# A change to a kernel

A Trainium2 kernel in raw Bass. Each change is traced through the code before it is run; then its result is given, and at the end why.

## The inputs

From the reference program:

~~~python
kernel_name = 'mk_gnn_preln_d1_gnn_r64_02fad3'
_drawn_inputs = setup_inputs
def setup_inputs(seed: int=0):
    np.random.seed(seed)
    _w = jnp.asarray
    def _rec_inputs():
        import jax
        import jax.numpy as jnp
        _gk = jax.random.key(seed)
        x = -0.000929 + 1 * jax.random.normal(jax.random.fold_in(_gk, 1), (100000, 32), jnp.float32)
        src = jax.random.randint(jax.random.fold_in(_gk, 2), (25000,), 0, 100000, jnp.int32)
        dst = jax.random.randint(jax.random.fold_in(_gk, 3), (25000,), 0, 100000, jnp.int32)
        _o = jnp.argsort(dst, stable=True)
        src = src[_o]
        dst = dst[_o]
        edge_attr_4 = 0.00086875 + 0.999764 * jax.random.normal(jax.random.fold_in(_gk, 11), (25000, 4), jnp.float32)
        edge_attr_8 = jax.random.uniform(jax.random.fold_in(_gk, 12), (25000, 8), jnp.float32, 0.0, 1)
        return (x, src, dst, edge_attr_4, edge_attr_8)
    x, src, dst, edge_attr_4, edge_attr_8 = _rec_inputs()
    def _L0_gnn_setup():
        import jax, jax.numpy as jnp
        import numpy as np
        N = 512
        E = 8192
        MUL = 8
        NB = 8
        HR = 64
        NTP = 4 * MUL * MUL
        AVG_NEI = 16.0
        INV_SQRT3 = 1.0 / np.sqrt(3.0)
        ALPHA = 1.0 / np.sqrt(2.0 * MUL)
        key = jax.random.key(seed)
        ks = jax.random.split(key, 12)
        h = jax.random.normal(ks[0], (N, 4 * MUL), jnp.float32)
        edge_index = jax.random.randint(ks[1], (2, E), 0, N)
        edge_sh = jax.random.normal(ks[2], (E, 4), jnp.float32)
        edge_radial = jax.random.uniform(ks[3], (E, NB), jnp.float32)
        def lin(k, fi, fo):
            return (jax.random.normal(k, (fi, fo), jnp.float32) / np.sqrt(fi)).astype(jnp.float32)
        W1 = lin(ks[4], NB, HR)
        b1 = jnp.zeros((HR,), jnp.float32)
        W2 = lin(ks[5], HR, HR)
        b2 = jnp.zeros((HR,), jnp.float32)
        W3 = lin(ks[6], HR, NTP)
        b3 = jnp.zeros((NTP,), jnp.float32)
        Ws = jax.random.normal(ks[7], (MUL, MUL), jnp.float32)
        Wv = jax.random.normal(ks[8], (MUL, MUL), jnp.float32)
        return dict(h=h, edge_index=edge_index, edge_sh=edge_sh, edge_radial=edge_radial, n_atoms=N, W1=W1, b1=b1, W2=W2, b2=b2, W3=W3, b3=b3, Ws=Ws, Wv=Wv)
    _L0_gnn_all = _L0_gnn_setup()
    _L0_gnn_in = {k: v for k, v in _L0_gnn_all.items() if k in ('W1', 'b1', 'W2', 'b2', 'W3', 'b3', 'Ws', 'Wv')}
    del _L0_gnn_all
    return {'x': x, 'src': src, 'dst': dst, 'edge_attr_4': edge_attr_4, 'edge_attr_8': edge_attr_8, 'L0_gnn_W1': _L0_gnn_in['W1'], 'L0_gnn_b1': _L0_gnn_in['b1'], 'L0_gnn_W2': _L0_gnn_in['W2'], 'L0_gnn_b2': _L0_gnn_in['b2'], 'L0_gnn_W3': _L0_gnn_in['W3'], 'L0_gnn_b3': _L0_gnn_in['b3'], 'L0_gnn_Ws': _L0_gnn_in['Ws'], 'L0_gnn_Wv': _L0_gnn_in['Wv']}
def setup_inputs(seed=0):
    import zlib
    import numpy as np
    out = dict(_drawn_inputs(seed))
    spreads = {'L0_gnn_b1': (0.0, 0.8), 'L0_gnn_b2': (0.0, 2.0), 'L0_gnn_b3': (0.0, 2.0)}
    factors = {'edge_attr_4': 3.787,
     'edge_attr_8': 8.0,
     'L0_gnn_W1': 4.731,
     'L0_gnn_W2': 4.337,
     'L0_gnn_W3': 3.972,
     'L0_gnn_Ws': 8.0,
     'L0_gnn_Wv': 6.018}
    for name, (base, spread) in spreads.items():
        noise = np.random.default_rng([zlib.crc32(name.encode()), seed]).standard_normal(out[name].shape)
        drawn = base * np.exp(spread * noise) if base else spread * noise
        out[name] = jnp.asarray(drawn.astype(out[name].dtype))
    for name, factor in factors.items():
        out[name] = (out[name] * factor).astype(out[name].dtype)
    return out
~~~

## The kernel

This version passes the check below. Parts that the changes do not touch are left out, as marked.

~~~python
import numpy as np
import concourse.bass as bass
from concourse import mybir
from contextlib import ExitStack
def gnn_layer(nc, x, src, dst, edge_sh, edge_radial, W1, b1, W2, b2, W3, b3, Ws, Wv, out):
    f32, bf16, i32 = mybir.dt.float32, mybir.dt.bfloat16, mybir.dt.int32
    ALU = mybir.AluOpType
    ACT = mybir.ActivationFunctionType
    X = mybir.AxisListType.X
    ds = bass.ds
    P = 128
    N, D = x.shape
    E = src.shape[0]
    MUL = Ws.shape[0]
    NB, HR = W1.shape
    NTP = W3.shape[1]
    EPS = 1e-5
    SCALE = float(1.0 / np.sqrt(2.0 * MUL) / np.sqrt(16.0))
    INV_SQRT3 = float(1.0 / np.sqrt(3.0))
    SELF = float(1.0 / np.sqrt(MUL))
    R = 16
    FULL = N // (P * R)
    CH = [(c * P * R, P, R) for c in range(FULL)]
# ... lines 24 to 28 left out
    NCH = len(CH)
    XS = 8
    DBODY = 8
    DLOOP = FULL // DBODY
    T = E // P
    TAIL = E - T * P
    UT, BT = 8, 4
    NU = T // UT
    NQ = 2 * NU + 1
    assert T + 1 == NU * UT + BT and TAIL > 0
    EARLY = NU // 2
    assert EARLY * 4 == FULL
    GT, GL, GA = 10, 7, 164
    GF = EARLY * GT
    LATE = NU // 2 - 1
    assert 0 <= GF + GL * LATE - (T + 1) <= 1
    DR = D + 1
    BW = BT * P
    NS = 4
    er_main = edge_radial[0:T * P, :].rearrange("(p t) k -> p (t k)", p=P)
    sh_main = edge_sh[0:T * P, :].rearrange("(p t) k -> p (t k)", p=P)
    dst_main = dst[0:T * P].rearrange("(p t) -> p t", p=P)
    src_main = src[0:T * P].rearrange("(p t) -> p t", p=P)
    src_tail = src[T * P:E].rearrange("(n a) -> n a", a=1)
    ctx = ExitStack()
    with ctx:
        def sb(name, shape, dt=f32):
            return ctx.enter_context(nc.sbuf_tensor(name, shape, dt))
        def sem(name):
            return ctx.enter_context(nc.semaphore(name))
        ident = sb("ident", [P, P])
        center = sb("center", [P, P])
        ones_g = sb("ones_g", [P, 4])
        wself = sb("wself", [P, P])
        wself32 = sb("wself32", [D, D])
        w1big = sb("w1big", [P, 4, P])
        w2blk = sb("w2blk", [P, P])
        w3blk = sb("w3blk", [P, 2 * NTP])
        b1col = sb("b1col", [P, 1])
        b2col = sb("b2col", [P, 1])
        epscol = sb("epscol", [P, 1])
        table_warm = sb("table_warm", [P, 1])
# ... lines 71 to 91 left out
        src_all = sb("src_all", [P, T + 1], i32)
        xg = sb("xg", [P, (T + 2) * D])
        gsum = sb("gsum", [P, GT])
        gc = sb("gc", [P, GT * D])
        gsq = sb("gsq", [P, GT * D])
        gvar = sb("gvar", [P, GT])
        gstd = sb("gstd", [P, GT])
        grstd = sb("grstd", [P, GT])
        h_all = sb("h_all", [P, (T + 2) * D])
        sh_all = sb("sh_all", [P, (T + 1) * 4])
        dst_i = sb("dst_i", [P, T + 1], i32)
        dst_f = sb("dst_f", [P, T + 1])
        er = [sb(f"er{i}", [P, P]) for i in range(3)]
        erT = sb("erT", [P, P])
        x1 = sb("x1", [P, 4 * P])
        x2 = sb("x2", [P, 2, 4 * P])
        coef = sb("coef", [P, 2, UT, 6 * MUL])
        dotp = sb("dotp", [P, UT * 3 * MUL])
        prod = sb("prod", [P, BT, 6 * 64])
        red = sb("red", [P, BT, 4, MUL])
# ... lines 112 to 126 left out
        ps = ctx.enter_context(nc.psum_tensor("ps", [P, 8 * 512], f32))
        def bank(b, n=1):
            return ps[:, b * 512:(b + n) * 512]
# ... lines 130 to 134 left out
        psMLP = bank(7)
        psER = bank(6)[:, 0:P]
        psDT = bank(4)
        psSUM = bank(5)[:, 0:BT * DR]
        names = """selfw_zero zeroed w_loaded selfw_loaded selfw_scaled selfw_placed pool_const dve_const b3_split b3_placed
            spare_stored landed dst_pad dst_loaded dst_cast sh_loaded
            xsum_done xc_done xT_ready xT_copied xc_ready rs_done v_ready y_ready std_done rstd_done y_used o_done
            gsum_done gc_done gsq_done gvar_done gstd_done grstd_done h_done
            erT_ready erT_copied l1_ready x1_done l2_ready x2_done
            dot_done coef_done tp_ready prod_done red_done outer_done msg_done
            dcol_done dT_ready sq_done eq_done first_done idxf_done idx_done
            sum_ready sums_done scattered scattered_last idxc_done carry_done late_landed erlast_loaded dve_zero b3_scaled""".split()
        s = {n: sem(n) for n in names}
        x_loaded = [sem(f"x_loaded{i}") for i in range(XS)]
        stored = [sem(f"stored{i}") for i in range(XS)]
        src_loaded, src_pad, srclast_loaded = sem("src_loaded"), sem("src_pad"), sem("srclast_loaded")
        gathered = [sem(f"gathered{i}") for i in range(2)]
        gathered_late = [sem(f"gathered_late{i}") for i in range(LATE)]
        er_loaded = [sem(f"er_loaded{i}") for i in range(2)]
        def rows(ap, c, base):
            _, p, r = CH[min(base, NCH - 1)]
            r0 = c * (P * R) if base < FULL else CH[base][0]
            return ap[ds(r0, p * r), :].rearrange("(p r) d -> p (r d)", p=p), p, r * D
        def late_tiles(j):
            return range(GF + j * GL, min(GF + (j + 1) * GL, T + 1))
        block = ctx.enter_context(nc.Block())
        @block.sync
        def _(sp):
            def load_er(u, slot):
                sp.dma_start(er[slot][:, 0:UT * NB], er_main[:, ds(u * UT * NB, UT * NB)])\
                  .then_inc(er_loaded[slot], 16)
            def load_x(c, base):
                if base >= XS:
                    sp.wait_ge(s["o_done"], c - XS + 1)
                v, p, n = rows(x, c, base)
                sp.dma_start(xin[0:p, base % XS, 0:n], v).then_inc(x_loaded[base % XS], 16)
            def store(c, base):
                sp.wait_ge(s["o_done"], c + 1)
                v, p, n = rows(out, c, base)
                sp.dma_start(v, oc[0:p, base % XS, 0:n]).then_inc(stored[base % XS], 16)
            lt = T - NU * UT
            sp.dma_start(src_all[:, 0:T], src_main).then_inc(src_loaded, 16)
            for c in range(2):
                load_x(c, c)
            sp.wait_ge(s["selfw_zero"], 1)
            sp.dma_start(wself32[0:MUL, 0:MUL], Ws).then_inc(s["selfw_loaded"], 16)
            for i in range(3):
                with nc.allow_non_contiguous_dma(reason="64 weights"):
                    sp.dma_start(wself32[MUL + i:D:3, MUL + i:D:3], Wv).then_inc(s["selfw_loaded"], 16)
            for c in range(2, 4):
# ... lines 185 to 189 left out
            for k in range(4):
                sp.wait_ge(s["xT_ready"], k + 1)
                load_x(k + 4, k + 4)
                if k == 0:
                    for h in range(2):
                        sp.dma_start(b3f[:, h * NTP:(h + 1) * NTP], b3.rearrange("(a n) -> a n", a=1)).then_inc(s["w_loaded"], 16)
                        sp.dma_start(w3blk[h * HR:(h + 1) * HR, h * NTP:(h + 1) * NTP], W3).then_inc(s["w_loaded"], 16)
                if k == 1:
                    for h in range(2):
                        sp.dma_start(w2blk[h * HR:(h + 1) * HR, h * HR:(h + 1) * HR], W2).then_inc(s["w_loaded"], 16)
                        sp.dma_start(b1col[h * HR:(h + 1) * HR, :], b1.rearrange("(n a) -> n a", a=1)).then_inc(s["w_loaded"], 16)
                        sp.dma_start(b2col[h * HR:(h + 1) * HR, :], b2.rearrange("(n a) -> n a", a=1)).then_inc(s["w_loaded"], 16)
                if k == 2:
                    sp.dma_start(dst_i[:, 0:T], dst_main).then_inc(s["dst_loaded"], 16)
                    sp.dma_start(sh_all[:, 0:T * 4], sh_main).then_inc(s["sh_loaded"], 16)
                for t in (2 * k, 2 * k + 1):
                    sp.dma_start(w1big[t * NB:(t + 1) * NB, t // 2, (t % 2) * HR:(t % 2 + 1) * HR], W1)\
                      .then_inc(s["w_loaded"], 16)
            load_er(0, 0)
            load_er(1, 1)
            sp.dma_start(er[2][:, 0:lt * NB], er_main[:, NU * UT * NB:T * NB]).then_inc(s["erlast_loaded"], 16)
            sp.dma_start(er[2][0:TAIL, lt * NB:(lt + 1) * NB], edge_radial[T * P:E, :]).then_inc(s["erlast_loaded"], 16)
            sp.dma_start(sh_all[0:TAIL, T * 4:T * 4 + 4], edge_sh[T * P:E, :]).then_inc(s["sh_loaded"], 16)
            sp.wait_ge(src_pad, 1)
            sp.dma_start(src_all[0:TAIL, T:T + 1], src_tail).then_inc(srclast_loaded, 16)
            sp.wait_ge(s["dst_pad"], 1)
            sp.dma_start(dst_i[0:TAIL, T:T + 1], dst[T * P:E].rearrange("(n a) -> n a", a=1)).then_inc(s["dst_loaded"], 16)
            sp.dma_start(out[N:N + BT * P, :].rearrange("(p r) d -> p (r d)", p=P), spare0[:, :]).then_inc(s["spare_stored"], 16)
            def node_pass(i, first):
                for k in range(DBODY):
                    c = i * DBODY + k
                    base = k if first else k + DBODY
                    if base >= XS:
                        store(c - XS, base - XS)
                        load_x(c, base)
            node_pass(0, True)
            with sp.Fori(1, DLOOP - 1) as i:
                node_pass(i, False)
            for k in range(DBODY):
                c = (DLOOP - 1) * DBODY + k
                store(c - XS, c - XS)
                load_x(c, c)
            for c in range(FULL, NCH):
                store(c - XS, c - XS)
                load_x(c, c)
            for c in range(NCH - XS, NCH):
                store(c, c)
            for v in range(LATE):
                sp.wait_ge(gathered_late[v], 16 * len(late_tiles(v)))
                sp.nop(nofuse=True).then_inc(s["late_landed"], 1)
                for h in range(2):
                    sp.wait_ge(s["erT_ready"], 2 * v + h + 1)
                    load_er(2 * v + 2 + h, h)
        @block.gpsimd
        def _(pool):
            pool.memset(ident[:, :], 0.0).then_inc(s["pool_const"], 1)
            pool.wait_ge(s["pool_const"], 1)
            pool.affine_select(out=ident[:, :], in_=ident[:, :], compare_op=ALU.not_equal, fill=1.0, base=0,
                               pattern=[[-1, P]], channel_multiplier=1).then_inc(s["pool_const"], 1)
            pool.iota(rank_w[:, :], pattern=[[1, 1]], base=(127 + 63) << 23, channel_multiplier=-(1 << 23))\
                .then_inc(s["pool_const"], 1)
            pool.iota(trash_i[:, :], pattern=[[P, BT]], base=N, channel_multiplier=1).then_inc(s["pool_const"], 1)
            pool.iota(dst_i[:, T:T + 1], pattern=[[1, 1]], base=N + (BT - 1) * P, channel_multiplier=1)\
                .then_inc(s["dst_pad"], 1)
            def gather(t):
                if t == T:
                    pool.wait_ge(srclast_loaded, 16)
                signal = gathered[t // GT % 2] if t < GF else gathered_late[(t - GF) // GL]
                pool.indirect_dma_start(xg[:, t * D:(t + 1) * D], None, x,
                                        bass.IndirectOffsetOnAxis(ap=src_all[:, t:t + 1], axis=0)).then_inc(signal, 16)
            pool.wait_ge(src_loaded, 16)
            for n in range(EARLY):
                if n >= 2:
                    pool.wait_ge(s["gsum_done"], n - 1)
                for t in range(n * GT, (n + 1) * GT):
                    gather(t)
            for t in range(GF, GA):
                gather(t)
            def scatter(q, k):
                def tile(a, signal):
                    pool.indirect_dma_start(out, bass.IndirectOffsetOnAxis(ap=idx_i[:, k % NS, a:a + 1], axis=0),
                                            sums[:, k % NS, a * DR:a * DR + D], None, compute_op=ALU.add)\
                        .then_inc(signal, 16)
                pool.wait_ge(s["idx_done"], q + 1)
                if k != 0:
                    pool.wait_ge(s["scattered"], q * 16 * (BT - 1))
                tile(BT - 1, s["scattered"])
                if k != 0:
                    pool.wait_ge(s["scattered_last"], q * 16)
                pool.nop(nofuse=True).then_inc(s["landed"], 1)
                for a in range(BT - 2, 0, -1):
                    tile(a, s["scattered"])
                tile(0, s["scattered_last"])
            for k in range(XS):
                pool.wait_ge(stored[k], 16 * len(range(k, NCH, XS)))
            pool.wait_ge(s["spare_stored"], 16)
            for q in range(NQ):
                if GA + q <= T:
                    gather(GA + q)
                scatter(q, q)
            pool.wait_ge(s["scattered"], NQ * 16 * (BT - 1))
            pool.wait_ge(s["scattered_last"], NQ * 16)
        @block.scalar
        def _(act):
            def copy_xT(c, base):
                _, p, r = CH[base]
                n = r // 4 * P if base >= FULL else R * D
                act.wait_ge(s["xT_ready"], c + 1)
                if base >= 4:
                    act.wait_ge(s["xc_ready"], c - 3)
                act.activation(xTs[:, base // 2 % 2, 0:n], psXT[0][:, 0:n], ACT.Copy).then_inc(s["xT_copied"], 2)
            def relu_square(c, base):
                _, p, r = CH[base]
# ... lines 303 to 322 left out
            def feat_square(n, w):
                act.wait_ge(s["gc_done"], n + 1)
                act.activation(gsq[:, 0:w * D], gc[:, 0:w * D], ACT.Square).then_inc(s["gsq_done"], 1)
            def feat_std(n, w):
                act.wait_ge(s["gvar_done"], n + 1)
                act.activation(gstd[:, 0:w], gvar[:, 0:w], ACT.Sqrt, bias=epscol[:, :], scale=1.0 / D)\
                   .then_inc(s["gstd_done"], 1)
            act.wait_ge(s["dve_const"], 1)
            act.activation(table_warm[:, :], epscol[:, :], ACT.Sqrt)
            def mlp_in(u, k):
                act.wait_ge(s["erT_ready"], u + 1)
                if k > 0:
                    act.wait_ge(s["l1_ready"], u)
                act.activation(erT[:, :], psER if k > 0 else psMLP[:, 0:P], ACT.Copy).then_inc(s["erT_copied"], 1)
            def mlp_one(u, k, w=4 * P):
                act.wait_ge(s["l1_ready"], u + 1)
                if k > 0:
                    act.wait_ge(s["l2_ready"], u)
                act.activation(x1[:, 0:w], psMLP[:, 0:w], ACT.Silu, bias=b1col[:, :]).then_inc(s["x1_done"], 1)
            def mlp_two(u, k, w=4 * P):
                act.wait_ge(s["l2_ready"], u + 1)
                if k > 1:
                    act.wait_ge(s["tp_ready"], 2 * u - 2)
                act.activation(x2[:, k % 2, 0:w], psMLP[:, 0:w], ACT.Silu, bias=b2col[:, :]).then_inc(s["x2_done"], 1)
            def dst_col(q, k):
                if k >= NS:
                    act.wait_ge(s["sq_done"], q - NS + 2)
                act.activation(dcol[:, k % NS, :], dst_f[:, ds(q * BT, BT)], ACT.Copy).then_inc(s["dcol_done"], 1)
            def node_step(c, base, i):
                if base < NCH and base % 2 == 0:
# ... lines 353 to 379 left out
            def copy_sums(q, k):
                act.wait_ge(s["sum_ready"], q + 1)
                if k >= NS:
                    act.wait_ge(s["landed"], q - NS + 2)
                act.activation(sums[:, k % NS, :], psSUM, ACT.Copy).then_inc(s["sums_done"], 1)
            def dst_square(q, k):
                act.wait_ge(s["dT_ready"], q + 1)
# ... lines 387 to 395 left out
            def dst_equal(q, k):
                act.wait_ge(s["sq_done"], q + 1)
                if k >= 2:
                    act.wait_ge(s["sum_ready"], q - 1)
                if k >= NS:
                    act.wait_ge(s["idx_done"], q - NS + 1)
# ... lines 402 to 412 left out
                m.then_inc(s["eq_done"], 1)
            act.wait_ge(s["w_loaded"], 16 * (2 + 8 + UT))
            mlp_one(0, 0)
            mlp_in(1, 1)
# ... lines 417 to 420 left out
            mlp_two(1, 1)
            def edge_pass(v, first, last):
                n = EARLY + v
                for h in range(2):
                    u, k = 2 * v + h, (h if first else h + 4)
                    q, kq = 2 * u, 2 * k
                    end = last and h == 1
                    if not end:
                        mlp_in(u + 2, k + 2)
                    if not (first and h == 0):
                        copy_sums(q - 1, kq - 1)
                    dst_square(q + 1, kq + 1)
                    if h == 0:
                        feat_std(n - 1, GT if first else GL)
                    if not end:
                        mlp_one(u + 2, k + 2, 2 * P if last else 4 * P)
                        dst_col(q + 3, kq + 3)
                    dst_equal(q + 1, kq + 1)
                    if h == 1 and not last:
                        feat_square(n, GL)
                    copy_sums(q, kq)
                    dst_square(q + 2, kq + 2)
                    if not end:
                        mlp_two(u + 2, k + 2, 2 * P if last else 4 * P)
                        dst_col(q + 4, kq + 4)
                    dst_equal(q + 2, kq + 2)
# ... lines 447 to 453 left out
        def _(pe):
# ... lines 455 to 471 left out
            def loaded_count(c, base):
                if isinstance(c, int):
                    return 16 * (c // XS + 1)
                return loop["i"] * (16 * DBODY // XS) + 16 * ((base - DBODY) // XS + 1)
# ... lines 476 to 483 left out
            def products(c, base):
                _, p, r = CH[base]
                pe.wait_ge(s["rs_done"], c + 1)
                if base >= 1:
                    pe.wait_ge(s["std_done"], c)
                if base >= 2:
                    pe.wait_ge(s["y_used"], c - 1)
                for g in range(r // 4):
                    m = pe.matmul(psV[base % 2][0:p, 4 * g:4 * g + 4], sqT[:, base % 2, g * P:g * P + p], ones_g[:, :],
                                  start=True, stop=True)
                m.then_inc(s["v_ready"], 1)
                for g in range(r // 4):
                    m = pe.matmul(psY[base % 2][0:p, g * P:(g + 1) * P], rT[:, base % 2, g * P:g * P + p], wself[:, :],
                                  start=True, stop=True)
                m.then_inc(s["y_ready"], 1)
            def er_turn(u, k, slot, loads):
                if slot < 2:
                    pe.wait_ge(er_loaded[slot], 16 * loads)
                else:
                    pe.wait_ge(s["erlast_loaded"], 32)
                if k > 0:
                    pe.wait_ge(s["erT_copied"], u)
                if k == 0:
                    pe.transpose(psMLP[:, 0:P], er[slot][:, :], ident[:, :]).then_inc(s["erT_ready"], 1)
                    return
                if k == 1:
                    pe.wait_ge(s["std_done"], NCH)
                pe.transpose(psER, er[slot][:, :], ident[:, :]).then_inc(s["erT_ready"], 1)
            def layer1(u, k, pairs=4):
                pe.wait_ge(s["erT_copied"], u + 1)
                if k > 0:
                    pe.wait_ge(s["x2_done"], u)
                for j in range(pairs):
                    m = pe.matmul(psMLP[:, j * P:(j + 1) * P], w1big[:, j, :], erT[:, :], start=True, stop=True)
                m.then_inc(s["l1_ready"], 1)
            def layer2(u, k, pairs=4):
                pe.wait_ge(s["x1_done"], u + 1)
                pe.matmul(psMLP[:, 0:pairs * P], w2blk[:, :], x1[:, 0:pairs * P], start=True, stop=True)\
                  .then_inc(s["l2_ready"], 1)
            def layer3(q, k, u):
                pe.wait_ge(s["x2_done"], u + 1)
                if k >= 2:
                    pe.wait_ge(s["prod_done"], q - 1)
                else:
                    pe.wait_ge(s["rs_done"], NCH)
                    pe.wait_ge(s["xT_copied"], NCH)
                for h in range(2):
                    j = 2 * (k % 2) + h
                    o = psTP[k % 2][:, h * 2 * NTP:(h + 1) * 2 * NTP]
                    pe.matmul(o, x2[:, k // 2 % 2, j * P:(j + 1) * P], w3blk[:, :], start=True, stop=False)
                    m = pe.matmul(o, ones3[:, :], b3rows[:, :], start=False, stop=True)
                m.then_inc(s["tp_ready"], 1)
            def dst_rows(q, k):
                pe.wait_ge(s["dcol_done"], q + 1)
                if k >= 1:
                    pe.wait_ge(s["sq_done"], q)
                else:
                    pe.wait_ge(s["y_used"], NCH - 1)
                for b in range(BT):
                    m = pe.transpose(psDT[:, b * P:(b + 1) * P], dcol[:, k % NS, b:b + 1].to_broadcast([P, P]), ident[:, :])
                m.then_inc(s["dT_ready"], 1)
            def node_step(c, base):
# ... lines 546 to 548 left out
                    centre(c - 1, base - 1)
                if 2 <= base <= NCH + 1:
                    if base == 2:
                        pe.wait_ge(s["selfw_placed"], 64)
                    products(c - 2, base - 2)
                if base == 6:
                    er_turn(0, 0, 0, 1)
                if base == 7:
                    pe.wait_ge(s["w_loaded"], 16 * (2 + 8 + UT))
                    layer1(0, 0)
            pe.wait_ge(s["pool_const"], 2)
            pe.wait_ge(s["dve_const"], 2)
            for k in range(DBODY):
                node_step(k, k)
            with pe.Fori(1, DLOOP) as i:
                loop["i"] = i
                for k in range(DBODY):
# ... lines 566 to 568 left out
            def sum_batch(q, k):
                pe.wait_ge(s["msg_done"], q + 1)
                pe.wait_ge(s["eq_done"], q + 1)
                if k >= 1:
                    pe.wait_ge(s["sums_done"], q)
                for a in range(BT):
                    for b in [a] + list(range(a)):
                        o, n = b * BW + (a - b) * P, (DR if b == a else D)
                        m = pe.matmul(psSUM[:, a * DR:a * DR + n], eq[:, k % 2, o:o + P], msg[:, k % 2, b, 0:n],
                                      start=(b == a), stop=(b == a - 1 and (a < BT - 1 or k == 0) or a == 0))
                if k >= 1:
                    pe.wait_ge(s["carry_done"], q)
                    a = BT - 1
                    m = pe.matmul(psSUM[:, a * DR:a * DR + D], ceq[:, k % 2, :], carry[:, (k - 1) % 2, :],
                                  start=False, stop=True)
                m.then_inc(s["sum_ready"], 1)
            er_turn(1, 1, 1, 1)
            layer2(0, 0)
            dst_rows(0, 0)
            pe.wait_ge(s["b3_placed"], 32)
            layer3(0, 0, 0)
            layer1(1, 1)
            layer2(1, 1)
            def edge_pass(v, first, last):
                for h in range(2):
                    u, k = 2 * v + h, (h if first else h + 4)
                    q, kq = 2 * u, 2 * k
                    end = last and h == 1
                    layer3(q + 1, kq + 1, u)
                    dst_rows(q + 1, kq + 1)
                    if not end:
                        er_turn(u + 2, k + 2, 2 if last else h, v + 2)
                    if not (first and h == 0):
                        sum_batch(q - 1, kq - 1)
                    if not end:
                        layer1(u + 2, k + 2, 2 if last else 4)
                    layer3(q + 2, kq + 2, u + 1)
                    dst_rows(q + 2, kq + 2)
                    sum_batch(q, kq)
                    if not end:
                        layer2(u + 2, k + 2, 2 if last else 4)
            edge_pass(0, True, False)
            with pe.Fori(1, NU // 2 - 1) as v:
                edge_pass(v, False, False)
            edge_pass(NU // 2 - 1, False, True)
            sum_batch(NQ - 2, NQ - 2)
            sum_batch(NQ - 1, NQ - 1)
        @block.vector
        def _(dve):
            dve.memset(onecol[:, :], 1.0)
            dve.memset(epscol[:, :], EPS).then_inc(s["dve_const"], 1)
            dve.memset(wself32[:, :], 0.0)
            dve.memset(wself[:, :], 0.0).then_inc(s["selfw_zero"], 1)
            for t in (er[0], er[1], er[2], w2blk, w3blk):
                dve.memset(t[:, :], 0.0)
            dve.memset(w1big[:, :, :], 0.0)
            dve.memset(lcnt[:, :, :], 0.0)
            dve.memset(sh_all[:, T * 4:T * 4 + 4], 0.0)
            dve.memset(xg[:, (T + 1) * D:(T + 2) * D], 0.0)
            dve.memset(src_all[:, T:T + 1], 0).then_inc(src_pad, 1)
            dve.memset(spare0[:, :], 0.0)
            dve.memset(b3rows[:, :], 0.0).then_inc(s["zeroed"], 1)
            dve.memset(ones_g[:, :], 0.0)
            dve.memset(center[:, :], 0.0)
            dve.memset(ones3[:, :], 0.0).then_inc(s["dve_zero"], 1)
            dve.wait_ge(s["dve_zero"], 1)
            dve.memset(ones3[0:3, :], 1.0)
            for g in range(4):
                dve.memset(ones_g[g * D:(g + 1) * D, g:g + 1], 1.0 / D)
                m = dve.memset(center[g * D:(g + 1) * D, g * D:(g + 1) * D], -1.0 / D)
            m.then_inc(s["dve_zero"], 1)
            dve.wait_ge(s["dve_zero"], 2)
            dve.wait_ge(s["pool_const"], 2)
            dve.tensor_tensor(center[:, :], center[:, :], ident[:, :], ALU.add).then_inc(s["dve_const"], 1)
            def scale_weights():
                dve.wait_ge(s["w_loaded"], 16 * (2 + 8 + UT))
                for w in (w3blk, b3f):
                    v = w[:, :].rearrange("p (h n) -> p h n", h=2)
                    dve.tensor_scalar(v[:, :, 0:MUL * MUL], v[:, :, 0:MUL * MUL], SCALE, None, ALU.mult)
                    dve.tensor_scalar(v[:, :, 2 * MUL * MUL:NTP], v[:, :, 2 * MUL * MUL:NTP], SCALE, None, ALU.mult)
                    m = dve.tensor_scalar(v[:, :, MUL * MUL:2 * MUL * MUL], v[:, :, MUL * MUL:2 * MUL * MUL],
                                          SCALE * INV_SQRT3, None, ALU.mult)
                    m.then_inc(s["b3_scaled"], 1)
                dve.wait_ge(s["b3_scaled"], 2)
                dve.tensor_copy(b3rows[0:1, :], b3f[:, :]).then_inc(s["b3_scaled"], 1)
                dve.wait_ge(s["b3_scaled"], 3)
                dve.tensor_tensor(b3f[:, :], b3f[:, :], b3rows[0:1, :], ALU.subtract).then_inc(s["b3_scaled"], 1)
                dve.wait_ge(s["b3_scaled"], 4)
                dve.tensor_copy(b3mid[:, :], b3f[:, :]).then_inc(s["b3_scaled"], 1)
                dve.wait_ge(s["b3_scaled"], 5)
                dve.tensor_tensor(b3r[:, :], b3f[:, :], b3mid[:, :], ALU.subtract).then_inc(s["b3_scaled"], 1)
                dve.wait_ge(s["b3_scaled"], 6)
                dve.tensor_copy(b3lo[:, :], b3r[:, :]).then_inc(s["b3_split"], 1)
            def row_sums(c, base):
# ... lines 663 to 676 left out
            def loaded_count(c, base):
                if isinstance(c, int):
                    return 16 * (c // XS + 1)
                return loop["i"] * (16 * DBODY // XS) + 16 * ((base - DBODY) // XS + 1)
            def node_rstd(c, base):
                _, p, r = CH[base]
                dve.wait_ge(s["std_done"], c + 1)
                dve.reciprocal(nrstd[0:p, base % 2, 0:r], nstd[0:p, base % 2, 0:r]).then_inc(s["rstd_done"], 1)
# ... lines 685 to 700 left out
            def store_count(c, base):
                if isinstance(c, int):
                    return 16 * (c // XS)
                return loop["i"] * (16 * DBODY // XS) + 16 * ((base - DBODY) // XS)
            def gathered_rows(t0, w):
                return xg[:, ds(t0 * D, w * D)].rearrange("p (t d) -> p t d", d=D)
            def feat_sum(n, t0, w):
                dve.tensor_reduce(gsum[:, 0:w], gathered_rows(t0, w), X, ALU.add).then_inc(s["gsum_done"], 1)
# ... lines 709 to 716 left out
            def feat_var(n, w):
                dve.wait_ge(s["gsq_done"], n + 1)
                dve.tensor_reduce(gvar[:, 0:w], gsq[:, 0:w * D].rearrange("p (t d) -> p t d", d=D), X, ALU.add)\
                   .then_inc(s["gvar_done"], 1)
            def feat_rstd(n, w):
                dve.wait_ge(s["gstd_done"], n + 1)
                dve.reciprocal(grstd[:, 0:w], gstd[:, 0:w]).then_inc(s["grstd_done"], 1)
            def feat_scale(n, t0, w):
                dve.wait_ge(s["grstd_done"], n + 1)
                dve.scalar_tensor_tensor(out=h_all[:, ds(t0 * D, w * D)].rearrange("p (t d) -> p t d", d=D),
                                         in0=gc[:, 0:w * D].rearrange("p (t d) -> p t d", d=D), scalar=0.0,
                                         in1=grstd[:, 0:w].rearrange("p (t a) -> p t a", a=1).to_broadcast([P, w, D]),
                                         op0=ALU.max, op1=ALU.mult).then_inc(s["h_done"], 1)
            def node_step(c, base, i):
# ... lines 731 to 739 left out
                if centring:
                    odd = base % 8 == 2
                    dve.wait_ge(gathered[odd], (i if odd else i + 1) * (16 * GT))
                    feat_sum(n, n * GT, GT)
                if out_too:
# ... lines 745 to 782 left out
            for c in range(FULL, NCH + 2):
                node_step(c, c, DLOOP)
            def coefs(u, k, w=UT):
                t0 = u * UT
                hs = h_all[:, ds(t0 * D, w * D)].rearrange("p (t d) -> p t d", d=D)[:, :, 0:MUL]
                hv = h_all[:, ds(t0 * D, w * D)].rearrange("p (t d) -> p t d", d=D)[:, :, MUL:D]
                sh = sh_all[:, ds(t0 * 4, w * 4)].rearrange("p (t k) -> p t k", k=4)
                c = coef[:, k % 2, 0:w, :]
                dp = dotp[:, 0:w * 24].rearrange("p (t u i) -> p t u i", u=MUL, i=3)
                dve.tensor_tensor(dp, hv.rearrange("p t (u i) -> p t u i", i=3),
                                  sh[:, :, 1:4].rearrange("p t (a i) -> p t a i", a=1).to_broadcast([P, w, MUL, 3]),
                                  ALU.mult)
                m = dve.tensor_tensor(c[:, :, 0:MUL], hs, sh[:, :, 0:1].to_broadcast([P, w, MUL]), ALU.mult)
                m.then_inc(s["dot_done"], 1)
                dve.tensor_tensor(c[:, :, 3 * MUL:6 * MUL].rearrange("p t (i u) -> p t i u", i=3),
                                  hv.rearrange("p t (u i) -> p t i u", i=3),
                                  sh[:, :, 0:1].rearrange("p t (a i) -> p t a i", a=1).to_broadcast([P, w, 3, MUL]),
                                  ALU.mult)
                dve.tensor_copy(c[:, :, 2 * MUL:3 * MUL], hs)
                dve.wait_ge(s["dot_done"], u + 1)
                dve.tensor_reduce(c[:, :, MUL:2 * MUL], dp, X, ALU.add).then_inc(s["coef_done"], 1)
            def index_rank(q, k):
                dve.wait_ge(s["sums_done"], q + 1)
                rank = sums[:, k % NS, :].rearrange("p (t d) -> p t d", d=DR)[:, :, D]
                dve.scalar_tensor_tensor(out=first[:, :], in0=rank, scalar=rank_max[:, :], in1=dmt_all[:, ds(q * BT, BT)],
                                         op0=ALU.is_lt, op1=ALU.mult).then_inc(s["first_done"], 1)
# ... lines 809 to 813 left out
            def index_carry(q, k):
                dve.wait_ge(s["idxf_done"], q + 1)
                dve.scalar_tensor_tensor(out=carry[:, k % 2, :], in0=idx_f[:, 0:1].to_broadcast([P, D]), scalar=-0.5,
                                         in1=sums[:, k % NS, 0:D], op0=ALU.is_lt, op1=ALU.mult).then_inc(s["carry_done"], 1)
                dve.wait_ge(s["eq_done"], q + 2)
                dve.wait_ge(s["carry_done"], q + 1)
                dve.scalar_tensor_tensor(out=idx_f[:, 0:1], in0=ccnt[:, k % NS, :], scalar=0.5, in1=idx_f[:, 0:1],
                                         op0=ALU.is_lt, op1=ALU.mult).then_inc(s["idxc_done"], 1)
            def index_out(q, k, last=False):
                if last:
                    dve.wait_ge(s["idxf_done"], q + 1)
                else:
                    dve.wait_ge(s["idxc_done"], q + 1)
                dve.tensor_tensor(idx_i[:, k % NS, :], idx_f[:, :], trash[:, :], ALU.add).then_inc(s["idx_done"], 1)
            def products(q, k, u):
                r = k % 2
                w = psTP[k % 2].rearrange("p (t n) -> p t n", n=NTP)
                c = coef[:, k // 2 % 2, r * BT:(r + 1) * BT, :]
                dve.wait_ge(s["tp_ready"], q + 1)
                dve.wait_ge(s["coef_done"], u + 1)
                dve.tensor_tensor(prod[:, :, 0:192].rearrange("p t (g w) -> p t g w", w=MUL),
                                  w[:, :, 0:192].rearrange("p t (g w) -> p t g w", w=MUL),
                                  c[:, :, 0:24].rearrange("p t (g a) -> p t g a", a=1).to_broadcast([P, BT, 24, MUL]), ALU.mult)
                for i in range(3):
                    m = dve.tensor_tensor(prod[:, :, 192 + 64 * i:256 + 64 * i].rearrange("p t (g w) -> p t g w", w=MUL),
                                          w[:, :, 192:256].rearrange("p t (g w) -> p t g w", w=MUL),
                                          c[:, :, 24 + 8 * i:32 + 8 * i].rearrange("p t (g a) -> p t g a", a=1)
                                          .to_broadcast([P, BT, MUL, MUL]), ALU.mult)
                m.then_inc(s["prod_done"], 1)
# ... lines 843 to 846 left out
            def sum_scalars(q, k):
                if k >= 2:
                    dve.wait_ge(s["sum_ready"], q - 1)
                dve.tensor_reduce(msg[:, k % 2, :, 0:MUL], prod[:, :, 0:128].rearrange("p t (u w) -> p t w u", w=MUL),
                                  X, ALU.add)
# ... lines 852 to 858 left out
            def vectors(q, k):
                dve.wait_ge(s["outer_done"], q + 1)
                dve.tensor_tensor(msg[:, k % 2, :, MUL:D].rearrange("p t (w i) -> p t w i", i=3),
                                  outer[:, :, :].rearrange("p t (w i) -> p t w i", i=3),
                                  red[:, :, 1:4, :].rearrange("p t i w -> p t w i"), ALU.add).then_inc(s["msg_done"], 1)
            dve.wait_ge(s["sh_loaded"], 32)
            def edge_pass(v, first, last):
                n = EARLY + v
                t0 = GF + v * GL
                was, ww = ((EARLY - 1) * GT, GT) if first else (t0 - GL, GL)
                for h in range(2):
                    u, ku = 2 * v + h, (h if first else h + 4)
                    dve.wait_ge(s["h_done"], n - 1 + h)
                    coefs(u, ku)
                    if first and h == 1:
                        index_rank(0, 0)
                        index_later(0, 0)
                        index_carry(0, 0)
                        index_out(0, 0)
                    for r in range(2):
                        q, k = 2 * u + r, 2 * ku + r
                        ready = not first or h * r == 1
                        products(q, k, u)
                        if h == 1 and r == 0 and not last:
                            dve.wait_ge(s["late_landed"], v + 1)
                            feat_sum(n, t0, GL)
                        if ready:
                            index_rank(q - 2, k - 2)
                        sum_vectors(q, k)
                        if h == 1 and r == 0 and not last:
                            feat_centre(n, t0, GL)
                        if ready:
                            index_later(q - 2, k - 2)
                        if h == 0 and r == 0:
                            feat_var(n - 1, ww)
                        if ready:
                            index_carry(q - 2, k - 2)
                        sum_scalars(q, k)
                        if ready:
                            index_out(q - 2, k - 2)
                        outer_product(q, k)
                        if h == 0 and r == 1:
                            feat_rstd(n - 1, ww)
                        vectors(q, k)
                        if h == 0 and r == 1:
                            feat_scale(n - 1, was, ww)
            edge_pass(0, True, False)
            with dve.Fori(1, NU // 2 - 1) as v:
                edge_pass(v, False, False)
            edge_pass(NU // 2 - 1, False, True)
            q = NQ - 1
            dve.wait_ge(s["h_done"], EARLY + LATE)
            coefs(NU, NU, BT)
            products(q, q, NU)
            index_rank(q - 2, q - 2)
            sum_vectors(q, q)
# ... lines 915 to 927 left out
_INS = ["x", "src", "dst", "edge_attr_4", "edge_attr_8", "L0_gnn_W1", "L0_gnn_b1", "L0_gnn_W2", "L0_gnn_b2",
        "L0_gnn_W3", "L0_gnn_b3", "L0_gnn_Ws", "L0_gnn_Wv"]
def kernel(**inputs):
# ... lines 931 to 936 left out
    for name in _INS:
        a = _np.ascontiguousarray(inputs[name])
        arrays[f"in_{name}_dram"] = a
        args.append(nc.dram_tensor(f"in_{name}_dram", a.shape, _mybir.dt.from_np(a.dtype), kind="ExternalInput").ap())
    n, d = inputs["x"].shape
    spare = 4 * 128
    args.append(nc.dram_tensor("out_dram", (n + spare, d), _mybir.dt.float32, kind="ExternalOutput").ap())
# ... lines 944 to 947 left out
~~~

## The check

Each version is built for the chip and then run in the instruction-level simulator with its race detector on. The run must end, and the outputs must be finite and agree with the reference within bounds. A version can fail by a data race, a semaphore race, a deadlock, NaN or inf, wrong values, a read of memory that it has not written, or a refusal by the build. The simulator fills memory that was never written with NaN and refuses most reads of bytes that still belong to an earlier tile.

## Change 1, to the kernel above

~~~diff
--- before.py
+++ after.py
@@ -38,7 +38,8 @@
     assert T + 1 == NU * UT + BT and TAIL > 0
     EARLY = NU // 2
     assert EARLY * 4 == FULL
-    GT, GL, GA = 10, 7, 164
+    GT, GL, GA, RT = 10, 7, 157, 5
+    G1 = T + 1 - RT
     GF = EARLY * GT
     LATE = NU // 2 - 1
     assert 0 <= GF + GL * LATE - (T + 1) <= 1
@@ -101,7 +102,7 @@
         sh_all = sb("sh_all", [P, (T + 1) * 4])
         dst_i = sb("dst_i", [P, T + 1], i32)
         dst_f = sb("dst_f", [P, T + 1])
-        er = [sb(f"er{i}", [P, P]) for i in range(3)]
+        er_all = sb("er_all", [P, (NU + 1) * P])
         erT = sb("erT", [P, P])
         x1 = sb("x1", [P, 4 * P])
         x2 = sb("x2", [P, 2, 4 * P])
@@ -143,26 +144,23 @@
             erT_ready erT_copied l1_ready x1_done l2_ready x2_done
             dot_done coef_done tp_ready prod_done red_done outer_done msg_done
             dcol_done dT_ready sq_done eq_done first_done idxf_done idx_done
-            sum_ready sums_done scattered scattered_last idxc_done carry_done late_landed erlast_loaded dve_zero b3_scaled""".split()
+            sum_ready sums_done scattered scattered_last idxc_done carry_done er_loaded dve_zero b3_scaled""".split()
         s = {n: sem(n) for n in names}
         x_loaded = [sem(f"x_loaded{i}") for i in range(XS)]
         stored = [sem(f"stored{i}") for i in range(XS)]
         src_loaded, src_pad, srclast_loaded = sem("src_loaded"), sem("src_pad"), sem("srclast_loaded")
         gathered = [sem(f"gathered{i}") for i in range(2)]
         gathered_late = [sem(f"gathered_late{i}") for i in range(LATE)]
-        er_loaded = [sem(f"er_loaded{i}") for i in range(2)]
+        gathered_row = [sem(f"gathered_row{i}") for i in range(RT)]
         def rows(ap, c, base):
             _, p, r = CH[min(base, NCH - 1)]
             r0 = c * (P * R) if base < FULL else CH[base][0]
             return ap[ds(r0, p * r), :].rearrange("(p r) d -> p (r d)", p=p), p, r * D
         def late_tiles(j):
             return range(GF + j * GL, min(GF + (j + 1) * GL, T + 1))
-        block = ctx.enter_context(nc.Block())
+        block = ctx.enter_context(nc.Block(no_gpsimd_drain=True))
         @block.sync
         def _(sp):
-            def load_er(u, slot):
-                sp.dma_start(er[slot][:, 0:UT * NB], er_main[:, ds(u * UT * NB, UT * NB)])\
-                  .then_inc(er_loaded[slot], 16)
             def load_x(c, base):
                 if base >= XS:
                     sp.wait_ge(s["o_done"], c - XS + 1)
@@ -172,7 +170,6 @@
                 sp.wait_ge(s["o_done"], c + 1)
                 v, p, n = rows(out, c, base)
                 sp.dma_start(v, oc[0:p, base % XS, 0:n]).then_inc(stored[base % XS], 16)
-            lt = T - NU * UT
             sp.dma_start(src_all[:, 0:T], src_main).then_inc(src_loaded, 16)
             for c in range(2):
                 load_x(c, c)
@@ -205,10 +202,8 @@
                 for t in (2 * k, 2 * k + 1):
                     sp.dma_start(w1big[t * NB:(t + 1) * NB, t // 2, (t % 2) * HR:(t % 2 + 1) * HR], W1)\
                       .then_inc(s["w_loaded"], 16)
-            load_er(0, 0)
-            load_er(1, 1)
-            sp.dma_start(er[2][:, 0:lt * NB], er_main[:, NU * UT * NB:T * NB]).then_inc(s["erlast_loaded"], 16)
-            sp.dma_start(er[2][0:TAIL, lt * NB:(lt + 1) * NB], edge_radial[T * P:E, :]).then_inc(s["erlast_loaded"], 16)
+            sp.dma_start(er_all[:, 0:T * NB], er_main).then_inc(s["er_loaded"], 16)
+            sp.dma_start(er_all[0:TAIL, T * NB:(T + 1) * NB], edge_radial[T * P:E, :]).then_inc(s["er_loaded"], 16)
             sp.dma_start(sh_all[0:TAIL, T * 4:T * 4 + 4], edge_sh[T * P:E, :]).then_inc(s["sh_loaded"], 16)
             sp.wait_ge(src_pad, 1)
             sp.dma_start(src_all[0:TAIL, T:T + 1], src_tail).then_inc(srclast_loaded, 16)
@@ -234,12 +229,14 @@
                 load_x(c, c)
             for c in range(NCH - XS, NCH):
                 store(c, c)
-            for v in range(LATE):
-                sp.wait_ge(gathered_late[v], 16 * len(late_tiles(v)))
-                sp.nop(nofuse=True).then_inc(s["late_landed"], 1)
-                for h in range(2):
-                    sp.wait_ge(s["erT_ready"], 2 * v + h + 1)
-                    load_er(2 * v + 2 + h, h)
+            sp.wait_ge(srclast_loaded, 16)
+            for p in range(P):
+                last = G1 + (RT if p < TAIL else RT - 1)
+                _, nodes = nc.values_load_multi_w_load_instructions(
+                    src_all[p:p + 1, G1:last], engines=[mybir.EngineType.SP], min_val=0, max_val=N - 1,
+                    skip_runtime_bounds_check_because="src holds rows of x")
+                for t, node in zip(range(G1, last), nodes):
+                    sp.dma_start(xg[p:p + 1, t * D:(t + 1) * D], x[ds(node, 1), :]).then_inc(gathered_row[t - G1], 16)
         @block.gpsimd
         def _(pool):
             pool.memset(ident[:, :], 0.0).then_inc(s["pool_const"], 1)
@@ -252,8 +249,6 @@
             pool.iota(dst_i[:, T:T + 1], pattern=[[1, 1]], base=N + (BT - 1) * P, channel_multiplier=1)\
                 .then_inc(s["dst_pad"], 1)
             def gather(t):
-                if t == T:
-                    pool.wait_ge(srclast_loaded, 16)
                 signal = gathered[t // GT % 2] if t < GF else gathered_late[(t - GF) // GL]
                 pool.indirect_dma_start(xg[:, t * D:(t + 1) * D], None, x,
                                         bass.IndirectOffsetOnAxis(ap=src_all[:, t:t + 1], axis=0)).then_inc(signal, 16)
@@ -284,7 +279,7 @@
                 pool.wait_ge(stored[k], 16 * len(range(k, NCH, XS)))
             pool.wait_ge(s["spare_stored"], 16)
             for q in range(NQ):
-                if GA + q <= T:
+                if GA + q < G1:
                     gather(GA + q)
                 scatter(q, q)
             pool.wait_ge(s["scattered"], NQ * 16 * (BT - 1))
@@ -496,19 +491,16 @@
                     m = pe.matmul(psY[base % 2][0:p, g * P:(g + 1) * P], rT[:, base % 2, g * P:g * P + p], wself[:, :],
                                   start=True, stop=True)
                 m.then_inc(s["y_ready"], 1)
-            def er_turn(u, k, slot, loads):
-                if slot < 2:
-                    pe.wait_ge(er_loaded[slot], 16 * loads)
-                else:
-                    pe.wait_ge(s["erlast_loaded"], 32)
+            def er_turn(u, k):
+                rows_in = er_all[:, ds(u * P, P)]
                 if k > 0:
                     pe.wait_ge(s["erT_copied"], u)
                 if k == 0:
-                    pe.transpose(psMLP[:, 0:P], er[slot][:, :], ident[:, :]).then_inc(s["erT_ready"], 1)
+                    pe.transpose(psMLP[:, 0:P], rows_in, ident[:, :]).then_inc(s["erT_ready"], 1)
                     return
                 if k == 1:
                     pe.wait_ge(s["std_done"], NCH)
-                pe.transpose(psER, er[slot][:, :], ident[:, :]).then_inc(s["erT_ready"], 1)
+                pe.transpose(psER, rows_in, ident[:, :]).then_inc(s["erT_ready"], 1)
             def layer1(u, k, pairs=4):
                 pe.wait_ge(s["erT_copied"], u + 1)
                 if k > 0:
@@ -552,7 +544,8 @@
                         pe.wait_ge(s["selfw_placed"], 64)
                     products(c - 2, base - 2)
                 if base == 6:
-                    er_turn(0, 0, 0, 1)
+                    pe.wait_ge(s["er_loaded"], 32)
+                    er_turn(0, 0)
                 if base == 7:
                     pe.wait_ge(s["w_loaded"], 16 * (2 + 8 + UT))
                     layer1(0, 0)
@@ -582,7 +575,7 @@
                     m = pe.matmul(psSUM[:, a * DR:a * DR + D], ceq[:, k % 2, :], carry[:, (k - 1) % 2, :],
                                   start=False, stop=True)
                 m.then_inc(s["sum_ready"], 1)
-            er_turn(1, 1, 1, 1)
+            er_turn(1, 1)
             layer2(0, 0)
             dst_rows(0, 0)
             pe.wait_ge(s["b3_placed"], 32)
@@ -597,7 +590,7 @@
                     layer3(q + 1, kq + 1, u)
                     dst_rows(q + 1, kq + 1)
                     if not end:
-                        er_turn(u + 2, k + 2, 2 if last else h, v + 2)
+                        er_turn(u + 2, k + 2)
                     if not (first and h == 0):
                         sum_batch(q - 1, kq - 1)
                     if not end:
@@ -619,12 +612,13 @@
             dve.memset(epscol[:, :], EPS).then_inc(s["dve_const"], 1)
             dve.memset(wself32[:, :], 0.0)
             dve.memset(wself[:, :], 0.0).then_inc(s["selfw_zero"], 1)
-            for t in (er[0], er[1], er[2], w2blk, w3blk):
+            for t in (w2blk, w3blk):
                 dve.memset(t[:, :], 0.0)
             dve.memset(w1big[:, :, :], 0.0)
             dve.memset(lcnt[:, :, :], 0.0)
             dve.memset(sh_all[:, T * 4:T * 4 + 4], 0.0)
-            dve.memset(xg[:, (T + 1) * D:(T + 2) * D], 0.0)
+            dve.memset(xg[:, T * D:(T + 2) * D], 0.0)
+            dve.memset(er_all[:, T * NB:], 0.0)
             dve.memset(src_all[:, T:T + 1], 0).then_inc(src_pad, 1)
             dve.memset(spare0[:, :], 0.0)
             dve.memset(b3rows[:, :], 0.0).then_inc(s["zeroed"], 1)
@@ -862,6 +856,12 @@
                                   outer[:, :, :].rearrange("p t (w i) -> p t w i", i=3),
                                   red[:, :, 1:4, :].rearrange("p t i w -> p t w i"), ALU.add).then_inc(s["msg_done"], 1)
             dve.wait_ge(s["sh_loaded"], 32)
+            def late_landed(v):
+                tiles = late_tiles(v)
+                dve.wait_ge(gathered_late[v], 16 * len([t for t in tiles if t < G1]))
+                for t in tiles:
+                    if t >= G1:
+                        dve.wait_ge(gathered_row[t - G1], 16 * (P if t < T else TAIL))
             def edge_pass(v, first, last):
                 n = EARLY + v
                 t0 = GF + v * GL
@@ -880,7 +880,7 @@
                         ready = not first or h * r == 1
                         products(q, k, u)
                         if h == 1 and r == 0 and not last:
-                            dve.wait_ge(s["late_landed"], v + 1)
+                            late_landed(v)
                             feat_sum(n, t0, GL)
                         if ready:
                             index_rank(q - 2, k - 2)
@@ -902,10 +902,8 @@
                         vectors(q, k)
                         if h == 0 and r == 1:
                             feat_scale(n - 1, was, ww)
-            edge_pass(0, True, False)
-            with dve.Fori(1, NU // 2 - 1) as v:
-                edge_pass(v, False, False)
-            edge_pass(NU // 2 - 1, False, True)
+            for v in range(NU // 2):
+                edge_pass(v, v == 0, v == NU // 2 - 1)
             q = NQ - 1
             dve.wait_ge(s["h_done"], EARLY + LATE)
             coefs(NU, NU, BT)
~~~

### Trace

1. The diff, in order.
 - Constants: GA goes from 164 to 157; RT=5 and G1=T+1-RT are added.
 - SBUF: three er tiles [P,P] become er_all [P,(NU+1)*P].
 - Semaphores: late_landed, erlast_loaded and the er_loaded list go; a single er_loaded and gathered_row[0..4] come.
 - Block gets no_gpsimd_drain=True.
 - SP: load_er goes, two er_all DMAs come; the late loop becomes register loads from src_all plus one-row DMAs into xg.
 - Pool: the t==T wait goes; the gather bound becomes G1.
 - PE: er_turn reads er_all[:, ds(u*P, P)]; the er_loaded wait moves to base 6.
 - DVE: memsets of er_all and of two xg tiles; late_landed(v) waits; the Fori over edge_pass is unrolled.

2. Numbers. E=25000, so T=195 and TAIL=40. NU=24, NQ=49, FULL=48, EARLY=12, GF=120, LATE=11. W1 is (8,64), so NB=8 and HR=64. G1=191. late_tiles(9) is 183..189 and late_tiles(10) is 190..195.

3. Can the new gather order deadlock? Pool gathers 120..156 up front, then tile 157+q before scatter(q) for q=0..33, ending at tile 190. So every tile below 191 is covered once. Before gather index g, Pool has run scatter(g-1), which needs idx_done of g. DVE reaches late_landed(v) at q=4v+2; index_out has by then run through batch 4v-1, giving idx_done 4v. At v=8, the last tile 182 needs g=25 against 32. At v=9, tile 189 needs g=32 against 36. At v=10, tile 190 needs g=33 against 40. The needed index values exist in time, so no cycle appears in the printed waits.

4. Do the row semaphores reach their targets? For p<40, last=196, so five rows are fetched; for p>=40, last=195, so four. gathered_row[0..3] reaches 16*128=2048 and gathered_row[4] reaches 16*40=640. DVE waits for exactly those totals. The Trainium skill (DMA page) warns that intermediate counts on a shared semaphore tell nothing about which bytes landed; each wait here is for the full total, so that warning does not bite. gathered_late[10] is awaited at 16, matching tile 190 alone.

5. Who writes rows 40..127 of xg tile 195, which no DMA fetches? `dve.memset(xg[:, T * D:(T + 2) * D], 0.0)` does. It precedes the src_all memset that increments src_pad on the same queue; SP passes src_pad before loading the tail and srclast_loaded before the row DMAs. The increment is on the later memset; ScalarE and VectorE queues are strict FIFO as the skill states, and all these memsets long precede the row DMAs. Those bytes are defined.

6. Does SP read src_all columns 191..194 after they land? SP waits only `srclast_loaded`, which covers column 195; columns 0..194 signal src_loaded. Pool waits src_loaded before gathering, DVE waits on `gathered[odd]` inside node_step, and SP has waited on o_done up to NCH by then. Which engine increments o_done lies in left-out lines, so this ordering is likely but not provable from the print. The SP registers used by 128 calls of the value loader also depend on the builder's release of registers, which is not shown; nothing is claimed there.

7. Is er_all fully written before PE reads it? The main DMA writes columns 0..T*NB, that is 0..1559. The memset writes 1560..3199. The tail DMA overwrites rows 0..39 of 1560..1567. PE waits er_loaded at 32, the sum of both DMAs. The wait between the memset and the tail DMA would sit in the left-out SP lines, where `zeroed` is a candidate; the er_all memset comes before the b3rows memset that signals it. No unwritten column is read: u=24 ends at 25*128=3200, the exact width.

8. Does er_turn read the right columns? The old load put `er_main[:, ds(u * UT * NB, UT * NB)]` into columns 0..63 of a 128-wide tile, with UT*NB=64; columns 64..127 stayed zero. The new DMA is dense: tile t occupies columns 8t..8t+7. Unit u owns tiles 8u..8u+7, hence columns 64u..64u+63. The new read is `er_all[:, ds(u * P, P)]`, which begins at 128u.
 - u=0: columns 0..127. After transposition, rows 0..63 hold tiles 0..7. w1big has nonzero weights only in rows t*8..t*8+7 for t=0..7, so rows 64..127 (tiles 8..15) meet zero weights. Correct.
 - u=1: columns 128..255. Rows 0..63 hold tiles 16..23, where tiles 8..15 are needed. Wrong edges.
 - u=12: columns 1536..1663. Tiles 192..194 and the tail column group appear, then zeros; tiles 96..103 are needed.
 - u=13..24: columns from 1664 on are the memset zeros, so the MLP sees a zero radial input for every edge there.

9. Could a later line undo this? layer1 multiplies `w1big[:, j, :]` by erT as it stands, and layers 2 and 3 use u only for x2 slots. coefs uses t0=u*UT on h_all and sh_all, and dst_col uses q*BT, so those stay on the right tiles. The radial weights of unit u are therefore paired with another unit's edges. The values are finite: real radials or zeros through Silu and biases. edge_attr_8 is scaled by 8 and W1, W2, W3 by about 4 to 5, so the weights depend strongly on the radial input and the messages for almost all of u=1..24 change by large amounts.

10. The unrolled DVE passes. For v>=1, ku=h+4 and u=2v+h share parity, and k=8+2h+r matches q=4v+2h+r modulo 4. Ring slots are the same as in the loop. Dropping the Pool drain leaves the two final scattered waits, totals 49*48 and 49*16, covering Pool's scatters; late gathers are awaited by DVE.

11. Weighing. The stride of 128 against a data stride of 64 is certain on every schedule and yields finite, wrong messages. The src_loaded ordering and the register supply are only open points behind unseen lines, and no printed wait forms a cycle. The forecast is wrong values, first arising at er_turn(1, 1).

Verdict before the run: it gives wrong values (chance of passing: 3 in 100).

### Result

The version was refused by the build.

~~~text
AssertionError: a register-held lhsT / LDWEIGHTS address is not supported with float32 operands
  line 448, in gnn_layer: @block.tensor
  line 605, in _: edge_pass(v, False, False)
  line 593, in edge_pass: er_turn(u + 2, k + 2)
  line 503, in er_turn: pe.transpose(psER, rows_in, ident[:, :]).then_inc(s["erT_ready"], 1)
~~~

## Trying a fix

The build refuses a float32 stationary operand whose address sits in a register. The change made `er_turn` slice `er_all[:, ds(u * P, P)]`; inside `pe.Fori(1, NU // 2 - 1)`, `u = 2 * v + h` comes from the loop register, so `pe.transpose(psER, rows_in, ...)` gets such an operand. The old `er[slot]` was fixed. A repair must supply a Python integer for `u`. Unrolling the PE passes, as the change does for VectorE, keeps the single load into `er_all`; fixed slots would undo it. The printed `er_turn(0, 0)` and `er_turn(1, 1)` already have integers. The same slice also carries the fault of step 8: unit u starts at column `u * UT * NB`, that is 64u, not 128u. Both are mended.

~~~diff
--- before.py
+++ after.py
@@ -493,5 +493,5 @@
                 m.then_inc(s["y_ready"], 1)
             def er_turn(u, k):
-                rows_in = er_all[:, ds(u * P, P)]
+                rows_in = er_all[:, ds(u * UT * NB, P)]
                 if k > 0:
                     pe.wait_ge(s["erT_copied"], u)
@@ -601,8 +601,6 @@
                     if not end:
                         layer2(u + 2, k + 2, 2 if last else 4)
-            edge_pass(0, True, False)
-            with pe.Fori(1, NU // 2 - 1) as v:
-                edge_pass(v, False, False)
-            edge_pass(NU // 2 - 1, False, True)
+            for v in range(NU // 2):
+                edge_pass(v, v == 0, v == NU // 2 - 1)
             sum_batch(NQ - 2, NQ - 2)
             sum_batch(NQ - 1, NQ - 1)
~~~

Every transpose now has a fixed address. Unit 24 reads columns 1536 to 1663 of 3200, all loaded or zeroed; each unit's upper 64 rows meet zero weights. The ring indices and wait totals match the loop's. PE gets more instructions, but no new tile or semaphore. The remaining risk is what the refusal hid: the SP row loads' registers and the order between `src_loaded` and SP's reads, which likely holds through `o_done`. These weigh less than the two closed faults. Chance of passing: 77 in 100.

The patched version passed the check.

The run confirms that the two hunks together pass the build and the reference comparison; neither was tested alone, and the patched version was not run on a chip. The patch cures the register fault. It gives up PE's rolled loop over the edge passes; the Fori over the node steps stays. The try's sentence that a repair must supply a Python integer for `u` is too strict: the message asks for an address that is not held in a register, and a copy of each unit into a fixed tile before the transpose would give that too, though it was not tried. `er_all` keeps its `(NU + 1) * P`, or 3200, columns, though reads now end at 1663, so its width is a place to trim. The order of SP's `src_all` reads still rests on left-out lines.

## Why change 1 failed

The deciding rule is the message's own: a float32 stationary operand needs an address known when the kernel is built. The Trainium skill's page on TensorE gives a transpose as `out = in.T @ identity`, beside its matmul `lhsT.T @ rhs`, so the transposed data is the stationary operand. Before the change, `slot` was a Python value, so even inside the loop the operand had constant bounds.

On a chip. The build refuses this version, so no program exists and nothing reaches a chip.

The trace in hindsight. The deciding question was missed at step 8. It computed the columns for each `u` correctly, but never asked whether the operand is legal once `u` comes from `pe.Fori`. Step 10 noted that the DVE passes were unrolled, yet no step set against this the PE loop, which the change leaves in place.

Step 11 then ranked wrong values first, though a build refusal precedes any run. The stride finding of step 8 holds on paper: 128 columns per unit against 64 loaded. It was never run by itself, since the build stopped; the patched version starts each unit at `u * UT * NB` and so lacks that fault. The idx_done counts of step 3, the totals of step 4 and the column bounds of step 7 recount correctly for the version traced. Step 9 has a harmless slip: in `layer2` and `layer3` `u` sets only the wait targets, and the x2 slot comes from `k`.

To carry over. When a change makes the address of a TensorE operand depend on a loop index, check whether that index is a Fori register, whether the operand is float32, and whether it is a matmul's or transpose's stationary operand. Where all three hold, the build refuses it.
